# First version of a hand-synchronised raw Bass kernel: instance norm, patch routing and an eight-expert 3x3 convolution with residual, pipelined over eight image groups

A Trainium2 kernel in raw Bass, reviewed for correctness before it was run.

## The reference

~~~python
import numpy as np
import jax
import jax.numpy as jnp
def _softmax(x, axis=-1):
    return jax.nn.softmax(x, axis=axis)
def _gelu(x):
    return jax.nn.gelu(x, approximate=True)
def _silu(x):
    return jax.nn.silu(x)
def _sigmoid(x):
    return jax.nn.sigmoid(x)
def _layernorm(x, axis=-1, eps=1e-05):
    m = jnp.mean(x, axis=axis, keepdims=True)
    v = jnp.var(x, axis=axis, keepdims=True)
    return (x - m) / jnp.sqrt(v + eps)
def _scatter_add(tgt, idx, src, axis=0):
    return tgt.at[idx].add(src)
def _segment_sum(src, seg, n):
    return jax.ops.segment_sum(src, seg, n)
kernel_name = 'mk_conv_preact_d1_conv_nchw64_r2_faa51e'
def setup_inputs(seed: int=0):
    np.random.seed(seed)
    _w = jnp.asarray
    def _rec_inputs():
        import jax
        import jax.numpy as jnp
        _gk = jax.random.key(seed)
        x = 7.22e-05 + 1 * jax.random.normal(jax.random.fold_in(_gk, 1), (32, 32, 32, 32), jnp.float32)
        return x
    x = _rec_inputs()
    def _L0_conv_setup():
        import jax, jax.numpy as jnp
        import numpy as np
        PS = 8
        E = 8
        def patchify(x, ps):
            B, C, h, w = x.shape
            nv, nh = (h // ps, w // ps)
            xp = jnp.pad(x, ((0, 0), (0, 0), (1, 1), (1, 1)))
            k = ps + 2
            iv = jnp.arange(nv)[:, None] * ps + jnp.arange(k)[None, :]
            ih = jnp.arange(nh)[:, None] * ps + jnp.arange(k)[None, :]
            win = xp[:, :, iv[:, None, :, None], ih[None, :, None, :]]
            return win.reshape(B * nv * nh, C, k, k)
        def unpatchify(y, h, w, ps):
            y = y[:, :, 1:-1, 1:-1]
            nv, nh = (h // ps, w // ps)
            C = y.shape[1]
            p = y.reshape(-1, C, nv * nh, ps * ps)
            B = p.shape[0]
            p = p.transpose(0, 1, 3, 2)
            p = p.reshape(B, C, ps, ps, nv, nh)
            p = p.transpose(0, 1, 4, 2, 5, 3)
            return p.reshape(B, C, h, w)
        key = jax.random.key(seed)
        k1, k2, k3 = jax.random.split(key, 3)
        C = 32
        x = jax.random.normal(k1, (32, C, 32, 32), dtype=jnp.float32)
        Wg = jax.random.normal(k2, (C, E), dtype=jnp.float32) * 0.05
        bg = jnp.zeros((E,), dtype=jnp.float32)
        Wexp = jax.random.normal(k3, (E, C, C, 3, 3), dtype=jnp.float32) * 0.05
        bexp = jnp.zeros((E, C), dtype=jnp.float32)
        return {'x': x, 'Wg': Wg, 'bg': bg, 'Wexp': Wexp, 'bexp': bexp}
    _L0_conv_all = _L0_conv_setup()
    _L0_conv_in = {k: v for k, v in _L0_conv_all.items() if k in ('Wg', 'bg', 'Wexp', 'bexp')}
    del _L0_conv_all
    return {'x': x, 'L0_conv_Wg': _L0_conv_in['Wg'], 'L0_conv_bg': _L0_conv_in['bg'], 'L0_conv_Wexp': _L0_conv_in['Wexp'], 'L0_conv_bexp': _L0_conv_in['bexp']}
def reference(x, L0_conv_Wg, L0_conv_bg, L0_conv_Wexp, L0_conv_bexp):
    import jax
    import jax.numpy as jnp
    def _L0_conv_ref(x, Wg, bg, Wexp, bexp):
        import jax, jax.numpy as jnp
        import numpy as np
        PS = 8
        E = 8
        def patchify(x, ps):
            B, C, h, w = x.shape
            nv, nh = (h // ps, w // ps)
            xp = jnp.pad(x, ((0, 0), (0, 0), (1, 1), (1, 1)))
            k = ps + 2
            iv = jnp.arange(nv)[:, None] * ps + jnp.arange(k)[None, :]
            ih = jnp.arange(nh)[:, None] * ps + jnp.arange(k)[None, :]
            win = xp[:, :, iv[:, None, :, None], ih[None, :, None, :]]
            return win.reshape(B * nv * nh, C, k, k)
        def unpatchify(y, h, w, ps):
            y = y[:, :, 1:-1, 1:-1]
            nv, nh = (h // ps, w // ps)
            C = y.shape[1]
            p = y.reshape(-1, C, nv * nh, ps * ps)
            B = p.shape[0]
            p = p.transpose(0, 1, 3, 2)
            p = p.reshape(B, C, ps, ps, nv, nh)
            p = p.transpose(0, 1, 4, 2, 5, 3)
            return p.reshape(B, C, h, w)
        B, C, H, W = x.shape
        v_pad = PS - H % PS
        h_pad = PS - W % PS
        x = jnp.pad(x, ((0, 0), (0, 0), (0, v_pad), (0, h_pad)))
        h, w = (x.shape[2], x.shape[3])
        patched = patchify(x, PS)
        feat = patched.mean(axis=(2, 3))
        logits = feat @ Wg + bg
        probs = jax.nn.softmax(logits, axis=-1)
        routing = jax.nn.one_hot(jnp.argmax(logits, axis=-1), E, dtype=probs.dtype) * probs
        def expert(w_, b_):
            y = jax.lax.conv_general_dilated(patched, w_, (1, 1), 'SAME', dimension_numbers=('NCHW', 'OIHW', 'NCHW'))
            return jax.nn.relu(y + b_[None, :, None, None])
        outs = jax.vmap(expert)(Wexp, bexp)
        combined = jnp.einsum('ne,encij->ncij', routing, outs)
        y = unpatchify(combined, h, w, PS)
        return y[:, :, :H, :W]
    def _gn(v, G=32, eps=1e-05):
        B_, C_, H_, W_ = v.shape
        g = v.reshape(B_, G, C_ // G, H_, W_)
        m = jnp.mean(g, axis=(2, 3, 4), keepdims=True)
        s = jnp.var(g, axis=(2, 3, 4), keepdims=True)
        return ((g - m) / jnp.sqrt(s + eps)).reshape(v.shape)
    def _ln_c(v, eps=1e-06):
        m = jnp.mean(v, axis=1, keepdims=True)
        s = jnp.var(v, axis=1, keepdims=True)
        return (v - m) / jnp.sqrt(s + eps)
    def _ln_t(v, eps=1e-05):
        m = jnp.mean(v, axis=-1, keepdims=True)
        s = jnp.var(v, axis=-1, keepdims=True)
        return (v - m) / jnp.sqrt(s + eps)
    def _to_tokens(v):
        B_, C_, H_, W_ = v.shape
        return v.reshape(B_, C_, H_ * W_).transpose(0, 2, 1)
    def _from_tokens(t, like):
        B_, C_, H_, W_ = like.shape
        return t.transpose(0, 2, 1).reshape(B_, C_, H_, W_)
    x = x + _L0_conv_ref(_gn(x), L0_conv_Wg, L0_conv_bg, L0_conv_Wexp, L0_conv_bexp)
    return x
_drawn_inputs = setup_inputs
def setup_inputs(seed=0):
    import zlib
    import numpy as np
    out = dict(_drawn_inputs(seed))
    spreads = {'L0_conv_bg': (0.0, 0.1), 'L0_conv_bexp': (0.0, 0.8)}
    factors = {}
    for name, (base, spread) in spreads.items():
        noise = np.random.default_rng([zlib.crc32(name.encode()), seed]).standard_normal(out[name].shape)
        drawn = base * np.exp(spread * noise) if base else spread * noise
        out[name] = jnp.asarray(drawn.astype(out[name].dtype))
    for name, factor in factors.items():
        out[name] = (out[name] * factor).astype(out[name].dtype)
    return out
~~~

## The kernel

A first version; none has passed the check yet.

The kernel normalises each image channel, cuts overlapping 10x10 windows, routes each patch to its argmax expert, and convolves it with that expert's weights only. The weights are gathered on the tensor engine by a one-hot matmul over three bf16 parts, so that fp32 accuracy is kept. Four images form a group. While one group is convolved, the next is normalised, routed and given its weights, with explicit semaphores and double buffers throughout. The scrambled window and block reshapes of the reference are reproduced through DRAM views, GpSimd copies and transposes.

~~~python
from contextlib import ExitStack
import concourse.bass as bass
from concourse import mybir
B, C, H, W = 32, 32, 32, 32
E, TAPS, PS = 8, 3, 8
NB = 5
NP = NB * NB
GI, GROUPS = 4, B // 4
GN = GI * NP
PIX = PS * PS
WIN = PS + 2
PITCH = NB * PS + 2
KROWS = PS * WIN
KC = TAPS * C + 1
NW = TAPS * C
WG = C // 16
PARTS = 3
LOT, LOTS = NB, NP // NB
CH = 5
CHUNKS = [(t, min(CH, NW - t)) for t in range(0, NW, CH)]
C_ID, C_OWN, C_PATCH, C_CODE, C_END = 0, 128, 256, 256 + NP, 384 + NP
def group_order(has_next):
    chunks = [("chunk", c) for c in range(len(CHUNKS))] if has_next else []
    order = []
    for n in range(NP):
        order.append(("conv", n))
        if has_next and n in (9, 11, 14):
            order.append(({9: "turn", 11: "logits", 14: "select"}[n],))
        if n >= 15 and chunks:
            order.append(chunks.pop(0))
        if n >= 20 and chunks:
            order.append(chunks.pop(0))
        if n >= LOT and n % LOT == 2:
            order.append(("blocks", n // LOT - 1))
    order.append(("blocks", LOTS - 1))
    order += chunks
    return order + [("channels", 0), ("channels", 1)]
def build(nc, x, wg, bg, wexp, bexp, consts, out):
    fp32, bf16 = mybir.dt.float32, mybir.dt.bfloat16
    ALU, ACT, AX = mybir.AluOpType, mybir.ActivationFunctionType, mybir.AxisListType
    with ExitStack() as ctx:
        def sb(name, shape, dt=fp32):
            return ctx.enter_context(nc.sbuf_tensor(name, shape, dt))
        def bank(name, banks=1):
            return ctx.enter_context(nc.psum_tensor(name, [128, 512 * banks], fp32))
        def sem(name):
            return ctx.enter_context(nc.semaphore(name))
        XG = [sb(f"XG{u}", [128, GN, KROWS]) for u in range(2)]
        WS = [sb(f"WS{u}", [128, GN, NW]) for u in range(2)]
        XC = sb("XC", [128, H * W])
        XR = [sb(f"XR{u}", [128, GI, 256]) for u in range(2)]
        XN = sb("XN", [128, PITCH * PITCH])
        WY = sb("WY", [128, GI * NP * C])
        Z = [sb(f"Z{i}", [128, LOT, PIX]) for i in range(2)]
        KEPT = sb("KEPT", [64, GI, 4, C * 4])
        WP = sb("WP", [128, C, TAPS, KC], bf16)
        BT = sb("BT", [128, WG])
        CONST = sb("CONST", [128, C_END])
        IDB = sb("IDB", [128, 128], bf16)
        WGT = sb("WGT", [C, E])
        BG = sb("BG", [128, E])
        STATS = sb("STATS", [128, GROUPS, 12])
        MV = sb("MV", [128, GROUPS, 2])
        VAR, ROOT, RSTD, NEWT = (sb(n, [128, GROUPS]) for n in ("VAR", "ROOT", "RSTD", "NEWT"))
        SUMS = sb("SUMS", [128, NP])
        FEAT = sb("FEAT", [128, C])
        FEATT = sb("FEATT", [C, GN])
        LOGIT, LMINUS, LEXP, LCODE = (sb(n, [128, E]) for n in ("LOGIT", "LMINUS", "LEXP", "LCODE"))
        LMAX, LSUM, LPICK, PROB = (sb(n, [128, 1]) for n in ("LMAX", "LSUM", "LPICK", "PROB"))
        HOT = sb("HOT", [128, 128], bf16)
        PSEL = sb("PSEL", [128, NP])
        HOTT = sb("HOTT", [128, GN], bf16)
        PB = [sb(f"PB{u}", [128, NP]) for u in range(2)]
        XALL = WS[1][:].rearrange("p n w -> p (n w)")[:, 0:GROUPS * H * W].rearrange("p (g f) -> p g f", g=GROUPS)
        Y = WY[0:PIX].rearrange("p (b f) -> p b f", b=GI)
        ident = CONST[:, C_ID:C_ID + 128]
        WROW = WG * TAPS * KC
        spare = XG[1][:].rearrange("p n k -> p (n k)")
        WR = spare[:, 0:WG * C * 9]
        W0 = spare[:, 1024:1024 + WROW]
        WPART = spare[:, 2048:2048 + PARTS * WROW // 2].bitcast(bf16).rearrange("p (t f) -> p t f", t=PARTS)
        conv_bank = [bank(f"conv_bank{i}") for i in range(2)]
        chunk_bank = [bank(f"chunk_bank{i}") for i in range(2)]
        channels_bank = [bank(f"channels_bank{i}") for i in range(2)]
        blocks_bank = bank("blocks_bank", 2)
        parts_dram = nc.dram_tensor("weight_parts", (PARTS, 128, WROW), bf16).ap()
        windows_dram = [nc.dram_tensor(f"windows{u}", (GI * C * NP, WIN * WIN), fp32).ap() for u in range(2)]
        sums_dram = nc.dram_tensor("sums", (GI * C, NP), fp32).ap()
        x_loaded = [sem(f"x_loaded{g}") for g in range(GROUPS)]
        xc_loaded = sem("xc_loaded")
        w_loaded, bias_loaded, small_loaded = sem("w_loaded"), sem("bias_loaded"), sem("small_loaded")
        parts_split, parts_written, wp_loaded = sem("parts_split"), sem("parts_written"), sem("wp_loaded")
        pads_set = sem("pads_set")
        chain = sem("chain")
        var_ready, root_ready, normalised = sem("var_ready"), sem("root_ready"), sem("normalised")
        windows_ready, windows_written = sem("windows_ready"), sem("windows_written")
        sums_ready, sums_written, feat_loaded = sem("sums_ready"), sem("sums_written"), sem("feat_loaded")
        xg_loaded = [sem(f"xg_loaded{u}") for u in range(2)]
        residual_loaded = [sem(f"residual_loaded{u}") for u in range(2)]
        turned, feat_ready, logits_done = sem("turned"), sem("feat_ready"), sem("logits_done")
        centred, exp_done = sem("centred"), sem("exp_done")
        onehot_ready, select_done, select_copied = sem("onehot_ready"), sem("select_done"), sem("select_copied")
        chunk_done, chunk_copied = sem("chunk_done"), sem("chunk_copied")
        conv_done, z_ready = sem("conv_done"), sem("z_ready")
        blocks_done, blocks_copied = sem("blocks_done"), sem("blocks_copied")
        pool_go, pe_go, kept_ready = sem("pool_go"), sem("pe_go"), sem("kept_ready")
        channels_done, out_ready, out_stored = sem("channels_done"), sem("out_ready"), sem("out_stored")
        NCH = len(CHUNKS)
        x_rows = x.rearrange("(g b) c h w -> g (b c) (h w)", b=GI)
        x_rows_all = x.rearrange("b c h w -> (b c) (h w)")
        x_quarters = x.rearrange("b c (v r) w -> (c v) b (r w)", v=4)
        out_quarters = out.rearrange("b c (v r) w -> (c v) b (r w)", v=4)
        block = ctx.enter_context(nc.Block())
        @block.sync
        def _(sp):
            sp.dma_start(WR, wexp.rearrange("e (g c) i h w -> (e g) (c i h w)", c=WG)).then_inc(w_loaded, 16)
            sp.dma_start(BT[:], bexp.rearrange("e (g c) -> (e g) c", c=WG)).then_inc(bias_loaded, 16)
            for g in range(GROUPS):
                sp.dma_start(XALL[:, g, :], x_rows[g]).then_inc(x_loaded[g], 16)
            sp.wait_ge(parts_split, 1)
            sp.dma_start(parts_dram.rearrange("t p f -> p t f"), WPART).then_inc(parts_written, 16)
            sp.wait_ge(parts_written, 16)
            sp.wait_ge(pads_set, 3)
            sp.dma_start(WP[0:PARTS * E].rearrange("p c k m -> p (c k m)"),
                         parts_dram.rearrange("t (e g) f -> (t e) (g f)", g=16)).then_inc(wp_loaded, 16)
            sp.dma_start(XC[:], x_rows[0]).then_inc(xc_loaded, 16)
            def patches(g, u):
                sp.wait_ge(windows_ready, g + 1)
                sp.dma_start(windows_dram[u].rearrange("(p k) w -> p (k w)", k=NP),
                             WY[:, 0:NP * WIN * WIN]).then_inc(windows_written, 16)
                sp.wait_ge(windows_written, g * 16 + 16)
                for ky in range(TAPS):
                    sp.dma_start(XG[u][ky * C:(ky + 1) * C],
                                 windows_dram[u].rearrange("(n j) w -> j n w", j=C)[:, :, ky * WIN:ky * WIN + KROWS]
                                 ).then_inc(xg_loaded[u], 16)
            def quarters(g, u):
                sp.dma_start(XR[u][:], x_quarters[:, bass.ds(g * GI, GI), :]).then_inc(residual_loaded[u], 16)
            sp.wait_ge(pads_set, 4)
            patches(0, 0)
            quarters(0, 0)
            def group(g, u, has_next, i):
                if has_next:
                    sp.wait_ge(normalised, g + 1)
                    sp.dma_start(XC[:], x_rows_all[bass.ds((g + 1) * GI * C, GI * C), :]).then_inc(xc_loaded, 16)
                    patches(g + 1, 1 - u)
                    sp.wait_ge(out_stored, g * 32 + 16)
                    quarters(g + 1, 1 - u)
                for q in range(2):
                    sp.wait_ge(out_ready, g * 2 + q + 1)
                    sp.dma_start(out_quarters[:, bass.ds(g * GI + 2 * q, 2), :],
                                 XR[u][:, 2 * q:2 * q + 2, :]).then_inc(out_stored, 16)
            sp.sem_inc(out_stored, 16)
            with sp.Fori(0, 3) as i:
                for u in range(2):
                    group(i * 2 + u, u, True, i)
            group(6, 0, True, 3)
            group(7, 1, False, 3)
            sp.wait_ge(out_stored, 16 + 32 * GROUPS)
        @block.gpsimd
        def _(pool):
            pool.dma_start(CONST[:], consts).then_inc(small_loaded, 16)
            pool.dma_start(WGT[:], wg).then_inc(small_loaded, 16)
            pool.dma_start(BG[:], bass.AP(bg.tensor, 0, [[0, 128], [1, E]])).then_inc(small_loaded, 16)
            regions = [(HOT[:], 0.0), (XN[:], 0.0), (WP[:], 0.0), (XG[0][TAPS * C:KC], 1.0)]
            for n, (region, value) in enumerate(regions):
                nc.gpsimd.memset(region, value).then_inc(pads_set, 1)
                pool.wait_ge(pads_set, n + 1)
            def features(g):
                pool.wait_ge(sums_ready, g + 1)
                pool.sem_inc(pool_go, 1)
                pool.dma_start(sums_dram, SUMS[:]).then_inc(sums_written, 16)
                pool.wait_ge(sums_written, g * 16 + 16)
                pool.sem_inc(pool_go, 1)
                pool.dma_start(FEAT[0:GN], sums_dram.rearrange("p k -> (p k)").rearrange("(n j) -> n j", j=C)
                               ).then_inc(feat_loaded, 16)
            def crop(g):
                pool.wait_ge(blocks_copied, g * LOTS + LOTS)
                pool.sem_inc(pool_go, 1)
                for b in range(GI):
                    nc.gpsimd.tensor_copy(KEPT[:, b].rearrange("p h (c v) -> p h c v", v=4),
                                          bass.AP(WY, b * NP * C, [[GI * NP * C, PIX], [1, 4], [NP, C], [NB, 4]])
                                          ).then_inc(kept_ready, 1)
            features(0)
            pool.wait_ge(parts_written, 16)
            nc.gpsimd.memset(XG[1][TAPS * C:KC], 1.0).then_inc(pads_set, 1)
            with pool.Fori(0, GROUPS - 1) as g:
                features(g + 1)
                crop(g)
            crop(GROUPS - 1)
        @block.vector
        def _(dve):
            steps = [0]
            def then_next(ins):
                steps[0] += 1
                ins.then_inc(chain, 1)
                dve.wait_ge(chain, steps[0])
            def restart_chain():
                dve.sem_clear(chain)
                steps[0] = 0
            then_next(nc.vector.memset(W0, 0.0))
            dve.wait_ge(w_loaded, 16)
            raw = WR.rearrange("p (c i k x) -> p c k i x", c=WG, i=C, k=TAPS)
            w0 = W0.rearrange("p (c x m) -> p c x m", c=WG, x=TAPS)
            for kx in range(TAPS):
                nc.vector.tensor_copy(w0[:, :, kx, 0:TAPS * C].rearrange("p c (k i) -> p c k i", k=TAPS),
                                      raw[:, :, :, :, kx])
            dve.wait_ge(bias_loaded, 16)
            then_next(nc.vector.tensor_copy(w0[:, :, 0, TAPS * C], BT[:]))
            then_next(nc.vector.tensor_copy(WPART[:, 0, :], W0))
            then_next(nc.vector.tensor_tensor(W0, W0, WPART[:, 0, :], ALU.subtract))
            then_next(nc.vector.tensor_copy(WPART[:, 1, :], W0))
            then_next(nc.vector.tensor_tensor(W0, W0, WPART[:, 1, :], ALU.subtract))
            nc.vector.tensor_copy(WPART[:, 2, :], W0).then_inc(parts_split, 1)
            dve.wait_ge(small_loaded, 16 * 3)
            nc.vector.tensor_copy(IDB[:], ident)
            for g in range(GROUPS):
                dve.wait_ge(x_loaded[g], 16)
                for h in range(2):
                    last = nc.vector.bn_stats(STATS[:, g, 6 * h:6 * h + 6], XALL[:, g, 512 * h:512 * (h + 1)])
            then_next(last)
            for g in range(GROUPS):
                last = nc.vector.bn_aggr(MV[:, g, :], STATS[:, g, :])
            then_next(last)
            nc.vector.tensor_scalar(VAR[:], MV[:, :, 1], 1e-5, None, ALU.add).then_inc(var_ready, 1)
            dve.wait_ge(root_ready, 1)
            then_next(nc.vector.reciprocal(RSTD[:], ROOT[:]))
            then_next(nc.vector.tensor_tensor(NEWT[:], RSTD[:], RSTD[:], ALU.mult))
            then_next(nc.vector.tensor_tensor(NEWT[:], NEWT[:], VAR[:], ALU.mult))
            then_next(nc.vector.tensor_scalar(NEWT[:], NEWT[:], -0.5, 1.5, ALU.mult, ALU.add))
            then_next(nc.vector.tensor_tensor(RSTD[:], RSTD[:], NEWT[:], ALU.mult))
            dve.wait_ge(pads_set, 2)
            restart_chain()
            def windows(g):
                dve.wait_ge(xc_loaded, g * 16 + 16)
                inside = bass.AP(XN, PITCH + 1, [[PITCH * PITCH, 128], [PITCH, H], [1, W]])
                nc.vector.tensor_scalar(inside, XC[:].rearrange("p (h w) -> p h w", w=W),
                                        MV[:, bass.ds(g, 1), 0], RSTD[:, bass.ds(g, 1)],
                                        ALU.subtract, ALU.mult).then_inc(normalised, 1)
                dve.wait_ge(normalised, g + 1)
                size = NB * WIN * WIN
                for vi in range(NB):
                    last = nc.vector.tensor_copy(
                        WY[:, vi * size:(vi + 1) * size].rearrange("p (h r s) -> p h r s", h=NB, r=WIN),
                        bass.AP(XN, vi * PS * PITCH, [[PITCH * PITCH, 128], [PS, NB], [PITCH, WIN], [1, WIN]]))
                last.then_inc(windows_ready, 1)
                dve.wait_ge(windows_ready, g + 1)
                nc.vector.tensor_reduce(SUMS[:], WY[:, 0:NB * size].rearrange("p (k w) -> p k w", k=NP),
                                        AX.X, ALU.add).then_inc(sums_ready, 1)
            def turn(g):
                dve.wait_ge(turned, g + 1)
                nc.vector.tensor_copy(FEATT[:], chunk_bank[0][0:C, 0:GN]).then_inc(feat_ready, 1)
            def routing(g):
                dve.wait_ge(logits_done, g + 1)
                then_next(nc.vector.scalar_tensor_tensor(LOGIT[0:GN], chunk_bank[0][0:GN, 128:128 + E],
                                                         1.0 / (WIN * WIN), BG[0:GN], ALU.mult, ALU.add))
                then_next(nc.vector.tensor_reduce(LMAX[0:GN], LOGIT[0:GN], AX.X, ALU.max))
                nc.vector.tensor_scalar(LMINUS[0:GN], LOGIT[0:GN], LMAX[0:GN], None,
                                        ALU.subtract).then_inc(centred, 1)
                dve.wait_ge(centred, g + 1)
                then_next(nc.vector.scalar_tensor_tensor(LCODE[0:GN], LMINUS[0:GN], 0.0,
                                                         CONST[0:GN, C_CODE:C_CODE + E], ALU.is_ge, ALU.mult))
                then_next(nc.vector.tensor_reduce(LPICK[0:GN], LCODE[0:GN], AX.X, ALU.min))
                nc.vector.tensor_scalar(HOT[0:GN], CONST[0:GN, C_CODE:C_CODE + 128], LPICK[0:GN], None, ALU.is_equal)
                dve.wait_ge(exp_done, g + 1)
                then_next(nc.vector.reciprocal(PROB[0:GN], LSUM[0:GN]))
                nc.vector.tensor_scalar(PSEL[0:GN], CONST[0:GN, C_PATCH:C_PATCH + NP], PROB[0:GN], None,
                                        ALU.mult).then_inc(onehot_ready, 1)
            def selection(g, u):
                dve.wait_ge(select_done, g + 1)
                nc.vector.tensor_copy(HOTT[:], chunk_bank[1][:, 0:GN])
                nc.vector.tensor_copy(PB[u][:], chunk_bank[1][:, 128:128 + NP]).then_inc(select_copied, 1)
            def weigh(g, u, lot):
                dve.wait_ge(conv_done, g * LOTS + lot + 1)
                prob = bass.AP(PB[u], lot * LOT, [[NP, 128], [1, LOT], [0, PIX]])
                nc.vector.scalar_tensor_tensor(Z[lot % 2][:],
                                               conv_bank[lot % 2][:, 0:LOT * PIX].rearrange("p (n s) -> p n s", s=PIX),
                                               0.0, prob, ALU.max, ALU.mult).then_inc(z_ready, 1)
            def residual(g, u, q, i):
                dve.wait_ge(residual_loaded[u], 16 * (i + 1))
                dve.wait_ge(channels_done, g * 2 + q + 1)
                cells = XR[u][:, 2 * q:2 * q + 2, :].rearrange("p b (r h s) -> p (b r) h s", h=4, s=PS)
                blocks = channels_bank[q][:].rearrange("p (h r s) -> p r h s", h=4, s=PS)
                nc.vector.tensor_tensor(cells, blocks, cells, ALU.add).then_inc(out_ready, 1)
            windows(0)
            turn(0)
            routing(0)
            selection(0, 0)
            dve.wait_ge(pads_set, 5)
            restart_chain()
            def group(g, u, has_next, i):
                if has_next:
                    windows(g + 1)
                weigh(g, u, 0)
                if has_next:
                    turn(g + 1)
                weigh(g, u, 1)
                if has_next:
                    routing(g + 1)
                    selection(g + 1, 1 - u)
                for lot in range(2, LOTS):
                    weigh(g, u, lot)
                for q in range(2):
                    residual(g, u, q, i)
                restart_chain()
            with dve.Fori(0, 3) as i:
                for u in range(2):
                    group(i * 2 + u, u, True, i)
            group(6, 0, True, 3)
            group(7, 1, False, 3)
        @block.scalar
        def _(act):
            act.wait_ge(var_ready, 1)
            nc.scalar.activation(ROOT[:], VAR[:], ACT.Sqrt).then_inc(root_ready, 1)
            def exponent(g):
                act.wait_ge(centred, g + 1)
                nc.scalar.activation(LEXP[0:GN], LMINUS[0:GN], ACT.Exp, accum_out=LSUM[0:GN]).then_inc(exp_done, 1)
            def chunk(g, u, c):
                t, n = CHUNKS[c]
                act.wait_ge(chunk_done, g * NCH + c + 1)
                nc.scalar.copy(bass.AP(WS[u], t, [[GN * NW, KC], [1, n], [NW, GN]]),
                               chunk_bank[c % 2][0:KC, 0:n * GN].rearrange("p (t n) -> p t n", n=GN)
                               ).then_inc(chunk_copied, 1)
            def blocks(g, lot):
                act.wait_ge(blocks_done, g * LOTS + lot + 1)
                nc.scalar.copy(Y[:, :, lot * LOT * C:(lot + 1) * LOT * C].rearrange("p b (n c) -> p n b c", c=C),
                               blocks_bank[0:PIX, 0:LOT * 128].rearrange("p (n b c) -> p n b c", n=LOT, b=GI)
                               ).then_inc(blocks_copied, 1)
            exponent(0)
            for c in range(NCH):
                chunk(0, 0, c)
            def group(g, u, has_next):
                if has_next:
                    act.wait_ge(windows_written, g * 16 + 32)
                for step in group_order(has_next):
                    if step[0] == "select":
                        exponent(g + 1)
                    elif step[0] == "chunk":
                        chunk(g + 1, 1 - u, step[1])
                    elif step[0] == "blocks":
                        blocks(g, step[1])
            with act.Fori(0, 3) as i:
                for u in range(2):
                    group(i * 2 + u, u, True)
            group(6, 0, True)
            group(7, 1, False)
        @block.tensor
        def _(pe):
            def turn(g):
                pe.wait_ge(feat_loaded, g * 16 + 16)
                nc.tensor.transpose(chunk_bank[0][0:C, 0:GN], FEAT[0:GN, :], CONST[0:GN, C_ID:C_ID + GN]
                                    ).then_inc(turned, 1)
            def logits(g):
                pe.wait_ge(feat_ready, g + 1)
                nc.tensor.matmul(chunk_bank[0][0:GN, 128:128 + E], FEATT[:], WGT[:],
                                 start=True, stop=True).then_inc(logits_done, 1)
            def select(g):
                pe.wait_ge(onehot_ready, g + 1)
                nc.tensor.matmul(chunk_bank[1][:, 0:GN], HOT[0:GN, :], IDB[0:GN, 0:GN], start=True, stop=True)
                nc.tensor.matmul(chunk_bank[1][:, 128:128 + NP], CONST[0:GN, C_OWN:C_OWN + 128],
                                 PSEL[0:GN], start=True, stop=True).then_inc(select_done, 1)
            def chunk(g, c):
                t, n = CHUNKS[c]
                if c < 2:
                    pe.wait_ge(select_copied, g + 1)
                else:
                    pe.wait_ge(chunk_copied, g * NCH + c - 1)
                for j in range(n):
                    kx, co = divmod(t + j, C)
                    last = nc.tensor.matmul(chunk_bank[c % 2][0:KC, j * GN:(j + 1) * GN],
                                            WP[:, co, kx, :], HOTT[:], start=True, stop=True)
                last.then_inc(chunk_done, 1)
            def conv(u, n):
                for kx in range(TAPS):
                    for b in range(GI):
                        patch = b * NP + n
                        o = conv_bank[n // LOT % 2][b * C:(b + 1) * C, n % LOT * PIX:(n % LOT + 1) * PIX]
                        taps = bass.AP(XG[u], patch * KROWS + kx, [[GN * KROWS, KC], [WIN, PS], [1, PS]])
                        last = nc.tensor.matmul(o, WS[u][0:KC, patch, kx * C:(kx + 1) * C], taps,
                                                start=kx == 0, stop=kx == TAPS - 1)
                return last
            def blocks(g, lot):
                pe.wait_ge(z_ready, g * LOTS + lot + 1)
                if lot:
                    pe.wait_ge(blocks_copied, g * LOTS + lot)
                pe.sem_inc(pe_go, 1)
                for j in range(LOT):
                    last = nc.tensor.transpose(blocks_bank[0:PIX, j * 128:(j + 1) * 128], Z[lot % 2][:, j, :], ident)
                last.then_inc(blocks_done, 1)
            def channels(g, q):
                for b in range(2):
                    pe.wait_ge(kept_ready, g * GI + 2 * q + b + 1)
                    pe.sem_inc(pe_go, 1)
                    for hi in range(4):
                        at = (hi * 2 + b) * PIX
                        last = nc.tensor.transpose(channels_bank[q][:, at:at + PIX], KEPT[:, 2 * q + b, hi],
                                                   CONST[0:PIX, C_ID:C_ID + PIX])
                last.then_inc(channels_done, 1)
            pe.wait_ge(small_loaded, 16 * 3)
            turn(0)
            logits(0)
            select(0)
            pe.wait_ge(wp_loaded, 16)
            for c in range(NCH):
                chunk(0, c)
            def group(g, u, has_next, i):
                pe.wait_ge(chunk_copied, (g + 1) * NCH)
                pe.wait_ge(xg_loaded[u], 16 * TAPS * (i + 1))
                for step in group_order(has_next):
                    if step[0] == "conv":
                        last = conv(u, step[1])
                        if step[1] % LOT == LOT - 1:
                            last.then_inc(conv_done, 1)
                    elif step[0] == "turn":
                        turn(g + 1)
                    elif step[0] == "logits":
                        logits(g + 1)
                    elif step[0] == "select":
                        select(g + 1)
                    elif step[0] == "chunk":
                        chunk(g + 1, step[1])
                    elif step[0] == "blocks":
                        blocks(g, step[1])
                    else:
                        channels(g, step[1])
            with pe.Fori(0, 3) as i:
                for u in range(2):
                    group(i * 2 + u, u, True, i)
            group(6, 0, True, 3)
            group(7, 1, False, 3)
def constants():
    import numpy as np
    c = np.zeros((128, C_END), np.float32)
    c[:, C_ID:C_ID + 128] = np.eye(128)
    for b in range(GI):
        for n in range(NP):
            c[b * NP + n, C_OWN + b * C:C_OWN + (b + 1) * C] = 1.0
            c[b * NP + n, C_PATCH + n] = 1.0
    c[:, C_CODE:C_CODE + 128] = 1.0
    for part in range(PARTS):
        c[:, C_CODE + part * E:C_CODE + (part + 1) * E] = np.arange(E) - E
    return c
def kernel(x, L0_conv_Wg, L0_conv_bg, L0_conv_Wexp, L0_conv_bexp):
    import numpy as np
    import concourse.bacc as bacc
    from concourse.bass_utils import run_bass_kernel_spmd
    nc = bacc.Bacc("TRN2", target_bir_lowering=False, num_devices=1)
    given = {"x": x, "wg": L0_conv_Wg, "bg": L0_conv_bg, "wexp": L0_conv_Wexp, "bexp": L0_conv_bexp}
    arrays = {name: np.ascontiguousarray(a) for name, a in given.items()}
    arrays["consts"] = constants()
    args = [nc.dram_tensor(name, a.shape, mybir.dt.from_np(a.dtype), kind="ExternalInput").ap()
            for name, a in arrays.items()]
    out = nc.dram_tensor("out", (B, C, H, W), mybir.dt.float32, kind="ExternalOutput").ap()
    build(nc, *args, out)
    result = run_bass_kernel_spmd(nc, [arrays], core_ids=[0])
    return result.results[0]["out"]
~~~

## The check

The check is the build for the chip, then a run in the instruction-level simulator with its race detector on. The run must end, and the outputs must be finite and agree with the reference within bounds. The ways it can end:

A. it passes
B. a data race: two accesses to the same memory (SBUF, PSUM or DRAM) that nothing orders, a PSUM bank conflict among them
C. a semaphore race: a wait that different increments can meet, or an increment or clear that is not ordered with a wait and can change what the wait sees
D. deadlock or hang: instructions wait on each other for ever, whether the build finds the cycle, the simulator stops, or the run times out
E. NaN or inf turns up in an output or on the way
F. wrong values: finite, but they differ from the reference by more than the check allows
G. a read of memory that was never written or still holds another tile's data, or an access out of bounds
H. the build refuses the kernel: no space, an operand or instruction that the hardware rules do not allow, or a check of the builder such as low-precision accumulation
I. the chip stops the program with an error

## The review, before the run

**Layout.** The reference reshapes without transposing, so window `c*25+k` becomes patch `n`, channel `j`, with `n*32+j` equal to it. `"(n j) w -> j n w"` and the flat view of `sums_dram` reproduce this. On the way out, the crop reads `h + 25*c + 5*v`, which is the inverse. `at = (hi*2+b)*PIX` matches `"p (h r s) -> p r h s"` with r = 16. The tap index peaks at 2+70+7 = 79, inside `KROWS` = 80. The bias row is nonzero only for kx = 0.

**Space.** SBUF comes to about 206.5 kB per partition against 208 KiB usable. PSUM uses 2+2+2+2 = 8 banks. `WR`, `W0` and `WPART` occupy 0–576, 1024–1606 and 2048–2921 of `XG[1]` and are disjoint. The ones row there is set only after `parts_written`.

**PSUM.**
- `conv_bank`: lot L overwrites what `weigh(L-2)` read. `blocks(L-2)` sits at n = 5L-3 and waits on `z_ready` before conv n = 5L. Across groups, `blocks(g,4)` closes it.
- Accumulation: kx is outermost and b selects the quadrant. Each `start` therefore clears only its own quadrant, per the Trainium skill's "PSUM — Partial Sum Buffer".
- `chunk_bank`: chunk c waits for `g*NCH + c - 1` copies, which covers c-2. Chunks 0 and 1 wait on `select_copied`. `turn` and `select` follow `chunk_copied >= (g+1)*NCH`.
- `blocks_bank`: five 128-column transposes put four in one bank and one in the next; none straddles. Lot 0 is ordered through `kept_ready`.
- `channels_bank`: DVE's `residual(g)` precedes the next group's `weigh`, whose `z_ready` PE awaits.

**SBUF reuse.**
- `WY`: ACT overwrites windows after `windows_written >= g*16+32`. The DVE reduction precedes `weigh`, hence `z_ready` and `blocks_done`. `windows(g+1)` follows `crop(g-1)` through `channels_done`. `windows(1)` is ordered after the DMA of `windows(0)`, because SP issues the next `XC` load only after `windows_written`.
- `Z`: lot 4 and the next lot 0 share a buffer; `blocks(g,4)` precedes the next `conv_done`.
- `XG`, `windows_dram`: `patches(g+2)` needs `windows(g+2)`, which follows `weigh(g,4)` and so all of group g's convolutions.
- `PB` has no DVE self-wait, but `select_copied` → chunk → conv → `conv_done` orders it.
- `KEPT`, `SUMS`, `FEAT`, `FEATT`, `HOT`, `PSEL`, `HOTT` are each closed by a similar chain.

**Semaphores.** `out_stored` starts with `sem_inc(16)`. Before `quarters(g+1)` the wait is 32g+16, exactly everything issued; the end value is 272. The skill's "DMA: Bandwidth & Descriptors" asks for a dedicated semaphore that is zero at first DMA use. This early increment bends that rule, although the arithmetic is unambiguous. `xg_loaded` counts 48 per use. `chain` is cleared only after its full count has been awaited on the same engine.

**Progress.** PE and ACT follow the same `group_order`; PE's direct waits on ACT name only earlier steps, and ACT's on PE name the same step. The 20 chunks place 15 inside the convolutions and 5 after. DVE's turn, routing and selection lie between the lots whose results PE needs. SP's wait on `out_ready` does not block the window load that DVE needs in that group. Loops cover 0–5 and then 6 and 7; GpSimd covers 1–7.

**Numerics.** Three bf16 parts hold a full fp32 weight. `LPICK` takes the first maximum, as argmax does. The probability is `1/LSUM` because the centred maximum is zero. One Newton step refines the reciprocal root. `XN` borders come from a memset, and every operand row read is written first.

**Least trusted.** `MV[:, bass.ds(g, 1), 0]` and `RSTD[:, bass.ds(g, 1)]` are pointer scalars at a register offset, the only dynamic compute operands. Next come the fp32 column tiles at partition 96 with a 2-D output against a 3-D moving operand, then `sem_clear(chain)`. All are questions of what the builder or detector accepts. No error in the dataflow was found.

Chances: A 56, B 9, C 9, D 5, E 1, F 4, G 2, H 12, I 2.

Forecast: A

## The result

The version passed the check.

## Why

The pass shows that the build took every operand, the race detector found no unordered pair, the run ended, and the outputs were finite and within bounds. It does not show which wait was needed. The orderings below are read from the code, and the slips are not run.

**`conv_bank` and `Z`.** `conv` holds no wait on DVE of its own before it reuses a convolution bank. The order comes from where the transposes stand: `if n >= LOT and n % LOT == 2:` puts `blocks` 0, 1 and 2 after patches 7, 12 and 17. Each waits on `z_ready`, and lots 2, 3 and 4 begin at patches 10, 15 and 20. Moving `blocks` 0 past patch 10 would let a matmul write the bank that `weigh` of lot 0 may still be reading.

**`chain`.** The waits are Python literals, while the group code is emitted twice inside `with dve.Fori(0, 3) as i:`. `routing` makes five steps, and the `restart_chain()` that ends each group returns the count to zero after step five has been awaited on DVE itself. Without that clear, the second trip would wait for numbers already reached, so `LMAX` could be computed from an unfinished `LOGIT`.

**`WY`.** It holds windows, then transposed blocks.
- In every group but the last, ACT's first block copy follows `act.wait_ge(windows_written, g * 16 + 32)`, so the next group's windows have already left.
- The DVE reduction of those windows precedes `weigh`, hence `z_ready` and `blocks_done`.
- The next windows wait behind `residual`, which needs `channels_done`, which needs all four `kept_ready` increments of the crop.
- A wait of `g * 16 + 16` would let block copies overwrite windows still being sent.

**`chunk_bank`.** There are 20 chunks. From chunk 2 on, `pe.wait_ge(chunk_copied, g * NCH + c - 1)` means chunk c-2 has been copied out. Chunks 0 and 1 wait on `select_copied`. The next group's transpose and logits come after `pe.wait_ge(chunk_copied, (g + 1) * NCH)`.

**Borrowed memory.** `XALL` lies in `WS[1]`. ACT first writes `WS[1]` for group 1, after a wait on `chunk_done`, whose matmuls follow DVE's `select_copied` and so its earlier `bn_stats`. The split weights lie in `XG[1]`, whose row of ones and window loads come only after `parts_written`.

**`WP`.** `sp.wait_ge(pads_set, 3)` places the zero fill before the load of 24 rows. Without it, the fill could erase weights. Rows 24 to 127 stay zero, and the matching rows of `HOTT` are zero because their code is 1.0 while `LPICK` is negative.

**`out_stored`.** After the initial 16, each group adds 32. The wait for `g*32+16` therefore means every store issued so far, and the last wait is 272. No wait names a count that part of one store and part of another could meet.

**Progress.** DVE runs `windows`, `weigh` 0, `turn`, `weigh` 1, `routing`, `selection`. PE asks for these in a compatible order: `blocks` 0 after patch 7, `turn` after 9, logits after 11, `blocks` 1 after 12, select after 14. Had `routing` stood before `turn` on DVE, DVE would wait for `logits_done`, while PE's logits waited for `feat_ready`, which the later `turn` raises. Neither could move.

**Numbers.** `feat` is the window sum over 100. The smallest code picks the first maximum. Three ones per `HOT` row add the three bf16 parts back together. The error margin and ties in the logits are not shown.

## On a chip

The page "DMA: Bandwidth & Descriptors" of the Trainium skill says a semaphore used by a DMA must be zero at its first DMA use, yet `sp.sem_inc(out_stored, 16)` runs before the first store; the simulator accepted it, and no chip run is shown. Timing and speed on the chip are also open.

## The review in hindsight

The forecast was right. What carried it was the tracing of `conv_bank`: "blocks(L-2) sits at n = 5L-3 and waits on `z_ready` before conv n = 5L". It turned an ordering with no wait in `conv` itself into an arithmetic fact. The `WY` chain through `crop`, `channels_done` and `residual` was equally decisive.

The three places it trusted least were register-offset pointer scalars, column tiles at partition 96 and `sem_clear(chain)`. These were questions of acceptance, and the run answered them in the kernel's favour.

There are four real gaps. The review never mentions that `XALL` occupies `WS[1]`, nor the order of the `WP` zero fill and its load. It covers seven buffers with "each closed by a similar chain" and quotes no line. For `chain` it says the count was awaited before the clear, but does not work out why literal counts inside `Fori` need that clear. All of these hold in the code, so the forecast did not suffer.

## What to carry to other kernels

When a bank or buffer is reused with no direct wait, write out the issue order as numbers and check that some earlier instruction on the writing engine already waited for the last reader. Where waits inside a runtime loop are fixed constants, check that the semaphore returns to zero each trip and that the clear follows a wait for its full count. For a DMA semaphore, compare each wait with the total issued so far, since the skill says two transfers in flight can together fill a partial count.
